# A change to a kernel

A Trainium2 kernel in raw Bass. Each change is traced through the code before it is run; then its result is given, and at the end why.

## The inputs

The reference program's inputs, by name, type and shape:

~~~text
x: float32 [256, 512]
src: int32 [4352]
dst: int32 [4352]
edge_weight: float32 [4352]
L0_gnn_W: float32 [512, 512]
L0_gnn_b: float32 [512]
L0_mix_W_qkv: float32 [512, 1536]
L0_mix_random_matrix: float32 [64, 32]
L0_mix_W_out: float32 [512, 512]
L0_mix_b_out: float32 [512]
L0_ffn_Wg: float32 [512, 8]
L0_ffn_bg: float32 [8]
L0_ffn_W1: float32 [8, 512, 64]
L0_ffn_b1: float32 [8, 64]
L0_ffn_W2: float32 [8, 64, 512]
L0_ffn_b2: float32 [8, 512]
L1_gnn_weight: float32 [512, 512]
L1_gnn_bias: float32 [512]
L1_mix_w_qkv: float32 [1536, 512]
L1_mix_b_qkv: float32 [1536]
L1_mix_w_proj: float32 [512, 512]
L1_mix_b_proj: float32 [512]
L1_mix_w_feat: float32 [256, 512]
L1_ffn_ln1_g: float32 [512]
L1_ffn_ln1_b: float32 [512]
L1_ffn_Wr: float32 [512, 64]
L1_ffn_codebook: float32 [64, 64]
L1_ffn_W1: float32 [64, 512, 64]
L1_ffn_b1: float32 [64, 64]
L1_ffn_W2: float32 [64, 64, 512]
L1_ffn_b2: float32 [64, 512]
L1_ffn_Ws1: float32 [512, 1024]
L1_ffn_bs1: float32 [1024]
L1_ffn_Ws2: float32 [1024, 512]
L1_ffn_bs2: float32 [512]
L1_ffn_ffln_g: float32 [512]
L1_ffn_ffln_b: float32 [512]
L1_ffn_Wf1: float32 [512, 64]
L1_ffn_bf1: float32 [64]
L1_ffn_Wf2: float32 [64, 512]
L1_ffn_bf2: float32 [512]
~~~

## The kernel

This version passes the check below. Parts that the changes do not touch are left out, as marked.

~~~python
from contextlib import ExitStack
import numpy as np
import concourse.bass as bass
from concourse import mybir
ALU = mybir.AluOpType
ACT = mybir.ActivationFunctionType
F32 = mybir.dt.float32
F32R = mybir.dt.float32r
F16 = mybir.dt.float16
I32 = mybir.dt.int32
U32 = mybir.dt.uint32
P = 128
T = 256
D = 512
NT = T // P
KT = D // P
EDGES = 4352
ET = EDGES // P
HEADS = 8
HD = D // HEADS
FD = HD // 2
E0 = 8
E1 = 64
DFF = 64
M1 = 256
SHARED_GROUPS = 2
GROUPS = SHARED_GROUPS + E1 * DFF // D
LN_EPS = 1e-5
NORM_EPS = 1e-6
DENOM_EPS = 1e-8
TEMP = 0.7
SHARED_SCALE = 0.25
LO_SCALE = 4096.0
HOTS = 4
TURN_AT, FOLD_AT, QUERY_AT, KEY_AT, VALUE_AT = 1, 3, 12, 15, 17
GNN_AT = VALUE_AT + NT * KT
SLOTS = 4
RAWS = 3
UNSPLIT = 2
V0, GNN0, OUT0, UP0, DOWN0, GNN1, K1, Q1, V1, PROJ1, FFN1 = range(11)
STATIC_AT = K1
def ffn1_blocks():
    order = [("up", 0)]
    for g in range(GROUPS):
        if g + 1 < GROUPS:
            order.append(("up", g + 1))
        order.append(("down", g))
    return order
FFN1_ORDER = ffn1_blocks()
BLOCKS = FFN1 + len(FFN1_ORDER)
def raw_index(i):
    return UNSPLIT + i + (1 if i >= STATIC_AT else 0)
RAW_STATIC = UNSPLIT + STATIC_AT
N_RAW = UNSPLIT + BLOCKS + 1
COL_B1_0, COL_LN_G, COL_LN_B, COL_FF_G, COL_FF_B, COL_BK, COL_BQ, COL_B1 = 0, 4, 8, 12, 16, 20, 24, 28
COL_BF1 = COL_B1 + 4 * GROUPS
COLS = COL_BF1 + 1
SM_R, SM_WG = 0, HD
SMALL = HD + KT * E0
ST_FEAT, ST_RF, ST_WF2 = 0, KT * M1, KT * (M1 + P)
ROW_GNN0, ROW_OUT0 = 3, 4
ROW_GNN1, ROW_PROJ1, ROW_V1, ROW_SH, ROW_F2 = 0, 1, 2, 3, 4
NORMS = (("ln0", 2), ("z", 2), ("ln1", 2), ("ln2", 2), ("ln4", 2), ("ln3", 2), ("ln5", 2))
LN = (("ln0", 2), ("ln1", 2), ("ln2", 2), ("ln3", 2), ("ln5", 2))
CUTS = (("ln0", 2), ("fold", 4), ("q", 1), ("k", 1), ("v", 2), ("adj", 2), ("pr", 2), ("kv", 1), ("z", 2), ("ln1", 2),
        ("ln2", 2), ("sup", 2), ("k1", 2), ("q1", 2), ("kp", 1), ("v1", 2), ("qp", 1), ("kv1", 2), ("y1", 2),
        ("ln4", 2), ("ln5", 2), ("f1", 2))
SERIES = {
    "bn": LN, "mv": LN, "var": LN, "rstd": LN, "xn": NORMS,
    "turned": tuple(n for n in NORMS if n[0] != "ln3"), "hi": CUTS, "lo": CUTS, "affine": (("ln4", 4), ("ln5", 4)), "affine2": (("ln4", 4), ("ln5", 4)),
    "f": (("q", 1), ("k", 1), ("g", 2), ("kv", 2), ("k1", 4), ("q1", 4), ("v1", 2)),
    "done": (("fold", 4), ("q", 1), ("k", 1), ("v", 2), ("g", 2), ("kv", 1), ("agg0", 2), ("z", 2), ("o", 2),
             ("lg0", 1), ("s", 2), ("k1", 2), ("q1", 2), ("v1", 2), ("agg1", 2), ("kv1", 2),
             ("ksum1", 1), ("den1", 1), ("p1", 2), ("r", 1), ("lg1", 1)),
}
def series(name):
    stage, _, what = name.rpartition("_")
    before = 0
    for other, times in SERIES.get(what, ()):
        if other == stage:
            return f"all_{what}", before
        before += times
    return name, 0
def nth(name, n):
    return series(name)[1] + n
def last_use(i):
    if i < FFN1:
        return (("v_done", 2), ("g_done", 2), ("o_done", 2), ("ffn0_up", 2),
                ("ffn0_out", 2), ("s_done", 2), ("k1_done", 2), ("q1_done", 2), ("v1_done", 2), ("p1_done", 2))[i]
    kind, g = FFN1_ORDER[i - FFN1]
    return f"ffn1_{kind}", 2 * g + 2
def gnn_kernel(nc, x, src, dst, ew, stream, cols, small, bg, rows0, rows1, codebook, b2_0, b2_1, out):
    with ExitStack() as ctx:
        def sb(name, shape, dt=F32):
            return ctx.enter_context(nc.sbuf_tensor(name, shape, dt))
        sems = {}
        def sem(name):
            name = series(name)[0]
            if name not in sems:
                sems[name] = ctx.enter_context(nc.semaphore(name))
            return sems[name]
        bank = [ctx.enter_context(nc.psum_tensor(f"bank{i}", [P, 512], F32)) for i in range(8)]
        raw = sb("raw", [P, RAWS, 2048])
        w_hi = [sb(f"w_hi{i}", [P, 2048], F32R) for i in range(SLOTS)]
        w_lo = [sb(f"w_lo{i}", [P, 2048], F32R) for i in range(SLOTS)]
        st_hi = sb("static_hi", [P, 2048], F32R)
        st_lo = sb("static_lo", [P, 2048], F32R)
        xs = sb("xs", [P, NT, D])
        base = sb("base", [P, NT, D])
# ... lines 110 to 113 left out
        v_lo = sb("v_lo", [P, 1024], F32R)
        pr_hi = sb("proj_hi", [P, 1024], F32R)
        pr_lo = sb("proj_lo", [P, 1024], F32R)
        wide_hi = sb("wide_hi", [P, 2048], F32R)
        wide_lo = sb("wide_lo", [P, 2048], F32R)
        qf_hi = sb("qf_hi", [P, 512], F32R)
        qf_lo = sb("qf_lo", [P, 512], F32R)
        kf_hi = sb("kf_hi", [P, 512], F32R)
        kf_lo = sb("kf_lo", [P, 512], F32R)
        fa = sb("fa", [P, 1024])
        fb = sb("fb", [P, 1024])
        adj_hi = sb("adj_hi", [P, 2, 512], F32R)
        adj_lo = sb("adj_lo", [P, 2, 512], F32R)
        sel = sb("sel", [P, E1 * DFF], F16)
        rows = sb("rows", [P, 5, D])
        colsb = sb("colsb", [P, COLS])
        smr = sb("small_raw", [P, SMALL])
        b2s = sb("b2s", [E1, D])
        cbs = sb("cbs", [64, E1])
        bgs = sb("bgs", [P, E0])
        ident = sb("ident", [P, P])
        iota = sb("iota", [P, T])
        blockmask = sb("blockmask", [P, 256])
        edge_i = sb("edge_i", [P, 2, ET], I32)
        edge_f = sb("edge_f", [P, 2, ET])
        ewf = sb("ewf", [P, ET])
        ew_hi = sb("ew_hi", [P, ET], F32R)
        ew_lo = sb("ew_lo", [P, ET])
        ones = sb("ones", [P, 2], F32R)
        ones32 = sb("ones32", [P, 2])
# ... lines 144 to 157 left out
        rden = sb("rden", [P, 2, 8])
        lg = sb("logits", [P, NT, E1])
        pe_ = sb("expl", [P, NT, E0])
        top = sb("top", [P, NT, 8])
        topi = sb("topi", [P, NT, 8], U32)
        topf = sb("topf", [P, NT, 8])
        wk = sb("wk", [P, NT, 8])
        comb = sb("comb", [P, NT, P])
        comb2 = xn[:, 1, 0:NT * P].rearrange("p (n e) -> p n e", n=NT)
        combT = blockmask
        combT16 = iota[:, 0:T // 2].bitcast(F16)
        rT = xn[0:64, 0, 0:T]
        f1_hi, f1_lo = pr_hi, pr_lo
        iota2 = smr[:, 0:64].bitcast(F16)
        deg = sb("deg", [P, NT])
        degr = sb("degr", [P, NT])
        block = ctx.enter_context(nc.Block())
        hots = (adj_hi[:, :, :].rearrange("p a b -> p (a b)"), adj_lo[:, :, :].rearrange("p a b -> p (a b)"),
                pr_hi[:, :], pr_lo[:, :])
        def flat(t):
            return t[:, :, :].rearrange("p a b -> p (a b)")
        def f32(ap):
            return ap.bitcast(F32)
        def tile_of(t, tt):
            return t[:, :].rearrange("p (k t) -> p k t", k=KT)[:, :, tt * P:(tt + 1) * P]
        def tile_of_bank(b):
            return bank[b][:, :].rearrange("p (k t) -> p k t", k=KT)
        def folded(t, n, h):
            return t[:, :].rearrange("p (m c) -> p m c", m=KT)[:, 2 * h:2 * h + 2, n * T:(n + 1) * T]
        @block.sync
        def _(sp):
            sp.dma_start(edge_i[:, 0, :], src).then_inc(sem("src_in"), 16)
            for tt in range(NT):
                sp.dma_start(xs[:, tt, :], x[tt * P:(tt + 1) * P, :]).then_inc(sem(f"x{tt}_in"), 16)
            def load(r):
                if r >= RAWS + UNSPLIT:
                    sp.wait_ge(sem("raw_used"), r - RAWS - UNSPLIT + 1)
                elif r >= RAWS:
                    sp.wait_ge(sem("fold_done"), nth("fold_done", 2 * (r - RAWS) + 2))
                sp.dma_start(raw[:, r % RAWS, :], stream[r]).then_inc(sem(f"raw_in{r % RAWS}"), 16)
            sp.dma_start(smr[:, :], small).then_inc(sem("small_in"), 16)
            load(0)
            sp.dma_start(bgs[:, :], bg[0, :].partition_broadcast(P)).then_inc(sem("bg_in"), 16)
            load(1)
            sp.dma_start(colsb[:, :], cols).then_inc(sem("cols_in"), 16)
            sp.dma_start(rows[:, 3:5, :], rows0.partition_broadcast(P)).then_inc(sem("rows0_in"), 16)
            load(2)
            sp.dma_start(b2s[0:E0, :], b2_0).then_inc(sem("b2_0_in"), 16)
            sp.dma_start(cbs[:, :], codebook).then_inc(sem("codebook_in"), 16)
            sp.dma_start(rows[:, 0:3, :], rows1[0:3, :].partition_broadcast(P)).then_inc(sem("rows1_in"), 16)
            for r in range(3, N_RAW):
                load(r)
                if r == 13:
                    sp.wait_ge(sem("ffn0_out"), 2)
                    sp.dma_start(b2s[:, :], b2_1).then_inc(sem("b2_1_in"), 16)
                    sp.dma_start(rows[:, 3:5, :], rows1[3:5, :].partition_broadcast(P)).then_inc(sem("rows2_in"), 16)
            for tt in range(NT):
                sp.wait_ge(sem("y_done"), nth("y_done", tt + 1))
                sp.dma_start(out[tt * P:(tt + 1) * P, :], xs[:, tt, :]).then_inc(sem("stored"), 16)
            sp.wait_ge(sem("stored"), 16 * NT)
        @block.gpsimd
        def _(pool):
            pool.memset(mhalf[:, :], -0.5).then_inc(sem("mhalf_made"), 1)
            pool.memset(ident[:, :], 0.0).then_inc(sem("zeroed"), 1)
            pool.iota(iota[:, :], [[1, T]], 0, 0, allow_small_or_imprecise_dtypes=True).then_inc(sem("iota_made"), 1)
            pool.wait_ge(sem("zeroed"), 1)
            pool.affine_select(out=ident[:, :], in_=ident[:, :], compare_op=ALU.not_equal, fill=1.0, base=0,
                               pattern=[[-1, P]], channel_multiplier=1).then_inc(sem("ident_made"), 1)
            def rsqrt(tag):
                pool.wait_ge(sem("mhalf_made"), 1)
                for tt in range(NT):
                    pool.wait_ge(sem(f"{tag}_var"), nth(f"{tag}_var", tt + 1))
                    pool.tensor_tensor(rstd[:, tt:tt + 1], ve[:, tt:tt + 1], mhalf[:, 0:1],
                                       ALU.pow).then_inc(sem(f"{tag}_rstd"), 1)
            rsqrt("ln0")
            pool.iota(pcol[:, 0:1], [[0, 1]], 0, 1, allow_small_or_imprecise_dtypes=True).then_inc(sem("pidx_made"), 1)
            pool.iota(blockmask[:, :], [[1, 4], [0, HD]], 0, 0,
                      allow_small_or_imprecise_dtypes=True).then_inc(sem("heads_made"), 1)
            pool.iota(sel[:, :], [[1, E1], [0, DFF]], 0, 0,
                      allow_small_or_imprecise_dtypes=True).then_inc(sem("experts_made"), 1)
            pool.wait_ge(sem("rows0_in"), 16)
            for tt in range(NT):
                pool.wait_ge(sem(f"x{tt}_in"), 16)
                pool.tensor_tensor(base[:, tt, :], xs[:, tt, :], rows[:, ROW_OUT0, :],
                                   ALU.add).then_inc(sem("base0"), 1)
            def base1():
                pool.wait_ge(sem("rows1_in"), 16)
                for n, row in enumerate((ROW_GNN1, ROW_PROJ1)):
                    for tt in range(NT):
                        if n == 0:
                            pool.wait_ge(sem("x2"), tt + 1)
                        else:
                            pool.wait_ge(sem("base1"), tt + 1)
                        pool.tensor_tensor(base[:, tt, :], (base if n else xs)[:, tt, :], rows[:, row, :],
                                           ALU.add).then_inc(sem("base1"), 1)
            def base2():
                pool.wait_ge(sem("rows2_in"), 16)
                for tt in range(NT):
                    pool.wait_ge(sem("ln3_xn"), nth("ln3_xn", tt + 1))
                    pool.tensor_tensor(base[:, tt, :], xs[:, tt, :], fa[:, tt * D:(tt + 1) * D],
                                       ALU.add).then_inc(sem("base2"), 1)
                for tt in range(NT):
                    pool.wait_ge(sem("base2"), tt + 1)
                    pool.tensor_tensor(base[:, tt, :], base[:, tt, :], rows[:, ROW_F2, :],
                                       ALU.add).then_inc(sem("base2"), 1)
            def low(i):
                pool.wait_ge(sem("hi_cut"), i + 1)
                pool.tensor_tensor(w_lo[i % SLOTS][:, :], raw[:, raw_index(i) % RAWS, :],
                                   f32(w_hi[i % SLOTS][:, :]), ALU.subtract).then_inc(sem("raw_used"), 1)
            def low_static():
                pool.wait_ge(sem("static_hi_cut"), 1)
                pool.tensor_tensor(st_lo[:, :], raw[:, RAW_STATIC % RAWS, :], f32(st_hi[:, :]),
                                   ALU.subtract).then_inc(sem("raw_used"), 1)
            for i in range(BLOCKS):
                if i == STATIC_AT:
                    low_static()
                if i == 6:
                    pool.wait_ge(sem("fold_done"), nth("fold_done", 4))
                    pool.iota(iota2[:, :], [[0, 2], [1, E1]], 0, 0,
                              allow_small_or_imprecise_dtypes=True).then_inc(sem("iota2_made"), 1)
                    rsqrt("ln1")
                if i == 7:
                    rsqrt("ln2")
                    base1()
                if i == 13:
# ... lines 283 to 287 left out
                    base2()
                low(i)
            rsqrt("ln5")
            for tt in range(NT):
                pool.wait_ge(sem("hmoe"), tt + 1)
# ... lines 293 to 295 left out
        def weights_ready(eng, i):
            eng.wait_ge(sem("raw_used"), raw_index(i) - UNSPLIT + 1)
        @block.tensor
        def _(pe):
            def mm3(o, a_hi, a_lo, b_hi, b_lo, first, last):
                pe.matmul(o, a_hi, b_hi, start=first, stop=False)
                pe.matmul(o, a_hi, b_lo, start=False, stop=False)
                return pe.matmul(o, a_lo, b_hi, start=False, stop=last)
            def grouped(o, parts, late, event, n, last=True):
                for k, (a_hi, a_lo, b_hi, b_lo) in enumerate(parts):
                    pe.matmul(o, a_hi, b_hi, start=(k == 0), stop=False)
                    if late == "a":
                        pe.matmul(o, a_hi, b_lo, start=False, stop=False)
                    else:
                        pe.matmul(o, a_lo, b_hi, start=False, stop=False)
                pe.wait_ge(sem(event), nth(event, n))
                for k, (a_hi, a_lo, b_hi, b_lo) in enumerate(parts):
                    x, y = (a_lo, b_hi) if late == "a" else (a_hi, b_lo)
                    ins = pe.matmul(o, x, y, start=False, stop=(last and k == len(parts) - 1))
                return ins
            def turn(tag, tt, halved=False):
                pe.wait_ge(sem(f"{tag}_xn"), nth(f"{tag}_xn", tt + 1))
                for kt in range(KT):
                    b = bank[(4 if halved and kt >= KT // 2 else 6) + tt]
                    ins = pe.transpose(b[:, kt * P:(kt + 1) * P], xn[:, tt, kt * P:(kt + 1) * P], ident[:, :])
                ins.then_inc(sem(f"{tag}_turned"), 1)
            def tokens_out(tag, banks, i, tt, kts=range(KT)):
                weights_ready(pe, i)
                for kt in kts:
                    a = slice(kt * T + tt * P, kt * T + (tt + 1) * P)
                    b = slice(kt * D, (kt + 1) * D)
                    ins = mm3(bank[banks[tt]][:, :], xT_hi[:, a], xT_lo[:, a], w_hi[i % SLOTS][:, b],
                              w_lo[i % SLOTS][:, b], kt == 0, kt == KT - 1)
                    if kt == KT - 1:
                        ins.then_inc(sem(tag), 1)
# ... lines 331 to 343 left out
            def fold(n, m):
                pe.wait_ge(sem("small_in"), 16)
                pe.wait_ge(sem(f"raw_in{n}"), 16)
                for kt in range(KT):
                    a = slice(kt * D + m * P, kt * D + (m + 1) * P)
                    o = bank[2 + 2 * n + m // 2][:, (m % 2) * T + kt * HD:(m % 2) * T + (kt + 1) * HD]
                    ins = pe.matmul(o, raw[:, n, a], smr[:, SM_R:SM_R + HD], start=True, stop=True)
                if m % 2 == 1:
                    ins.then_inc(sem("fold_done"), 1)
            def query(m):
                pe.wait_ge(sem("ln0_lo"), nth("ln0_lo", 2))
                pe.wait_ge(sem("fold_lo"), nth("fold_lo", 2))
                for kt in range(KT):
                    a = slice(kt * 512 + m * P, kt * 512 + (m + 1) * P)
                    b = slice(kt * T, (kt + 1) * T)
                    ins = mm3(bank[2][:, m * T:(m + 1) * T], wide_hi[:, a], wide_lo[:, a], xT_hi[:, b], xT_lo[:, b],
                              kt == 0, kt == KT - 1)
                if m == 1:
                    ins.then_inc(sem("q_done"), 1)
            def key(tt):
                pe.wait_ge(sem("fold_lo"), nth("fold_lo", 4))
                for kt in range(KT):
                    a = slice(kt * T + tt * P, kt * T + (tt + 1) * P)
                    b = slice(kt * 512 + T, kt * 512 + 2 * T)
                    ins = mm3(bank[3][:, tt * T:(tt + 1) * T], xT_hi[:, a], xT_lo[:, a], wide_hi[:, b],
                              wide_lo[:, b], kt == 0, kt == KT - 1)
                if tt == 1:
                    ins.then_inc(sem("k_done"), 1)
            def tokens_after(tag, o, i, tt, t_hi, t_lo, split):
                weights_ready(pe, i)
                pe.wait_ge(sem(f"{split}_hi"), nth(f"{split}_hi", tt + 1))
                parts = [(t_hi[:, kt * T + tt * P:kt * T + (tt + 1) * P], t_lo[:, kt * T + tt * P:kt * T + (tt + 1) * P],
                          w_hi[i % SLOTS][:, kt * D:(kt + 1) * D], w_lo[i % SLOTS][:, kt * D:(kt + 1) * D])
                         for kt in range(KT)]
                grouped(o, parts, "a", f"{split}_lo", tt + 1).then_inc(sem(tag), 1)
# ... lines 379 to 416 left out
            def aggregate(tag, banks, part):
                for tt in range(NT):
                    for h in range(2):
                        a = slice(part * T + tt * P, part * T + (tt + 1) * P)
                        b = slice(h * D, (h + 1) * D)
                        ins = mm3(bank[banks[tt]][:, :], adj_hi[:, h, a], adj_lo[:, h, a], pr_hi[:, b], pr_lo[:, b],
                                  h == 0, h == 1)
                    ins.then_inc(sem(tag), 1)
            pe.wait_ge(sem("pr_lo"), nth("pr_lo", 2))
            aggregate("agg0_done", (0, 1), 0)
            pe.wait_ge(sem("kv_lo"), nth("kv_lo", 1))
# ... lines 428 to 444 left out
            def spread(tag, g, j, m0):
                if g > SHARED_GROUPS:
                    pe.wait_ge(sem(f"{tag}_scaled"), nth(f"{tag}_scaled", 2 * g - 1 + j))
                for mm in range(2):
                    m = m0 + 2 * j + mm
                    ins = pe.matmul(bank[6 + j][:, mm * T:(mm + 1) * T], sel[:, m * P:(m + 1) * P],
                                    combT16[:, :], start=True, stop=True)
                ins.then_inc(sem(f"{tag}_spread"), 1)
            def up_half(tag, i, g, j):
                weights_ready(pe, i)
                if g:
                    pe.wait_ge(sem(f"{tag}_act"), nth(f"{tag}_act", 4 * g - 2 + 2 * j))
                for mm in range(2):
                    for kt in range(KT):
                        a = slice(kt * D + (2 * j + mm) * P, kt * D + (2 * j + mm + 1) * P)
                        b = slice(kt * T, (kt + 1) * T)
                        ins = mm3(bank[2 + j][:, mm * T:(mm + 1) * T], w_hi[i % SLOTS][:, a],
                                  w_lo[i % SLOTS][:, a], xT_hi[:, b], xT_lo[:, b], kt == 0, kt == KT - 1)
                ins.then_inc(sem(f"{tag}_up"), 1)
            def up(tag, i, routed, g, m0):
                for j in range(2):
                    up_half(tag, i, g, j)
                    if routed:
                        spread(tag, g, j, m0)
            def down_part(i, g, tt, m, first):
                a = slice((g % 2) * 1024 + m * T + tt * P, (g % 2) * 1024 + m * T + (tt + 1) * P)
                b = slice(m * D, (m + 1) * D)
                return mm3(bank[tt][:, :], wide_hi[:, a], wide_lo[:, a], w_hi[i % SLOTS][:, b],
                           w_lo[i % SLOTS][:, b], first and m == 0, False)
            def down(tag, i, g):
                weights_ready(pe, i)
                for j in range(2):
                    pe.wait_ge(sem(f"{tag}_act_lo"), nth(f"{tag}_act_lo", 2 * g + j + 1))
                    for m in (2 * j, 2 * j + 1):
                        for tt in range(NT):
                            ins = down_part(i, g, tt, m, g == 0)
                    ins.then_inc(sem(f"{tag}_down"), 1)
            def last_down(tag, i, g, b2_in, experts):
                weights_ready(pe, i)
                pe.wait_ge(sem(b2_in), 16)
                for tt in range(NT):
                    for m in range(KT):
                        if tt == 0 and m % 2 == 0:
                            pe.wait_ge(sem(f"{tag}_act_lo"), nth(f"{tag}_act_lo", 2 * g + m // 2 + 1))
                        down_part(i, g, tt, m, g == 0)
                    if tt == 0:
                        pe.wait_ge(sem(f"comb{tag[-1]}_T"), 1)
                    pe.matmul(bank[tt][:, :], combT[0:experts, tt * P:(tt + 1) * P], b2s[0:experts, :], start=False,
                              stop=True).then_inc(sem(f"{tag}_out"), 1)
            for tt in range(NT):
                turn("ln1", tt)
                pe.wait_ge(sem("ln1_full"), tt + 1)
                for kt in range(KT):
                    a = slice(kt * T + tt * P, kt * T + (tt + 1) * P)
                    b = slice(SM_WG + kt * E0, SM_WG + (kt + 1) * E0)
                    ins = pe.matmul(bank[4][:, 8 + tt * 8:16 + tt * 8], fb[:, a], smr[:, b], start=(kt == 0),
                                    stop=(kt == KT - 1))
            ins.then_inc(sem("lg0_done"), 1)
            pe.wait_ge(sem("ln1_lo"), nth("ln1_lo", 2))
            pe.wait_ge(sem("x1"), 2)
            up_half("ffn0", UP0, 0, 0)
            for tt in range(NT):
                pe.wait_ge(sem("comb0"), tt + 1)
                ins = pe.transpose(bank[5][:, tt * P:(tt + 1) * P], comb[:, tt, :], ident[:, :])
            ins.then_inc(sem("comb0_turned"), 1)
            up_half("ffn0", UP0, 0, 1)
            pe.wait_ge(sem("comb0_16"), 1)
            pe.wait_ge(sem("sel_made"), 1)
            for j in range(2):
                spread("ffn0", 0, j, 0)
            last_down("ffn0", DOWN0, 0, "b2_0_in", E0)
            pe.wait_ge(sem("x2"), 1)
            for tt in range(NT):
                turn("ln2", tt)
                tokens_after("s_done", bank[tt][:, :], GNN1, tt, xT_hi, xT_lo, "ln2")
            def turned_out(tag, banks, i):
                weights_ready(pe, i)
                for m in range(KT):
                    for kt in range(KT):
                        a = slice(kt * D + m * P, kt * D + (m + 1) * P)
                        b = slice(kt * T, (kt + 1) * T)
                        ins = mm3(bank[banks[m // 2]][:, (m % 2) * T:(m % 2 + 1) * T], w_hi[i % SLOTS][:, a],
                                  w_lo[i % SLOTS][:, a], xT_hi[:, b], xT_lo[:, b], kt == 0, kt == KT - 1)
                    if m % 2 == 1:
                        ins.then_inc(sem(tag), 1)
            turned_out("k1_done", (2, 3), K1)
            turned_out("q1_done", (4, 5), Q1)
            def features(n, name, b):
                pe.wait_ge(sem(f"{name}_lo"), nth(f"{name}_lo", 2))
                for tt in range(NT):
                    for kt in range(KT):
                        a = slice(n * 1024 + kt * T + tt * P, n * 1024 + kt * T + (tt + 1) * P)
                        f = slice(ST_FEAT + kt * M1, ST_FEAT + (kt + 1) * M1)
                        ins = mm3(bank[b][:, tt * M1:(tt + 1) * M1], wide_hi[:, a], wide_lo[:, a], st_hi[:, f],
                                  st_lo[:, f], kt == 0, kt == KT - 1)
                ins.then_inc(sem(f"{name}_feat"), 1)
            def norms(name, sq, c):
                pe.wait_ge(sem(f"{name}_sum"), 2)
                for tt in range(NT):
                    ins = pe.matmul(bank[7][:, c + tt:c + tt + 1], sq[:, tt * P:(tt + 1) * P], ones32[:, 0:1],
                                    start=True, stop=True)
                ins.then_inc(sem(f"{name}_norm"), 1)
            pe.wait_ge(sem("raw_used"), RAW_STATIC - UNSPLIT + 1)
# ... lines 548 to 565 left out
            for m in range(2):
# ... lines 567 to 572 left out
                for tt in range(NT):
                    a = slice(tt * M1 + m * P, tt * M1 + (m + 1) * P)
                    pe.matmul(bank[7][:, 16 + 2 * m:18 + 2 * m], kf_hi[:, a], ones[:, :], start=(tt == 0), stop=False)
                    ins = pe.matmul(bank[7][:, 16 + 2 * m:18 + 2 * m], kf_lo[:, a], ones[:, :], start=False,
# ... lines 577 to 580 left out
            for kt in range(KT):
                for m in range(2):
                    a = slice(m * D + kt * P, m * D + (kt + 1) * P)
                    b = slice(m * T, (m + 1) * T)
                    ins = mm3(bank[4 + kt // 2][:, (kt % 2) * T:(kt % 2 + 1) * T], xT_hi[:, a], xT_lo[:, a],
                              qf_hi[:, b], qf_lo[:, b], m == 0, m == 1)
                if kt % 2 == 1:
                    ins.then_inc(sem("y1_turned"), 1)
            pe.wait_ge(sem("ks1_lo"), nth("ks1_lo", 1))
            for tt in range(NT):
                for m in range(2):
                    a = slice(m * T + tt * P, m * T + (tt + 1) * P)
                    ins = mm3(bank[7][:, 24 + 2 * tt:26 + 2 * tt], qf_hi[:, a], qf_lo[:, a], ks_hi[:, m, 0:2],
                              ks_lo[:, m, 0:2], m == 0, m == 1)
            ins.then_inc(sem("den1_done"), 1)
            weights_ready(pe, PROJ1)
            pe.wait_ge(sem("y1_lo"), nth("y1_lo", 2))
            for tt in range(NT):
                for kt in range(KT):
                    a = slice(kt * T + tt * P, kt * T + (tt + 1) * P)
                    b = slice(kt * D, (kt + 1) * D)
                    ins = mm3(bank[2 + tt][:, :], v_hi[:, a], v_lo[:, a], w_hi[PROJ1 % SLOTS][:, b],
                              w_lo[PROJ1 % SLOTS][:, b], kt == 0, kt == KT - 1)
                ins.then_inc(sem("p1_done"), 1)
            def router_and_f(tag, b, t0, t1, split, n):
                pe.wait_ge(sem(f"{split}_hi"), nth(f"{split}_hi", n))
                parts = [(st_hi[:, ST_RF + kt * P:ST_RF + (kt + 1) * P], st_lo[:, ST_RF + kt * P:ST_RF + (kt + 1) * P],
                          xT_hi[:, kt * T + t0:kt * T + t1], xT_lo[:, kt * T + t0:kt * T + t1]) for kt in range(KT)]
                grouped(bank[b][:, t0:t1], parts, "b", f"{split}_lo", n).then_inc(sem(tag), 1)
            for tt in range(NT):
                turn("ln4", tt, True)
            router_and_f("r_done", 4, 0, T, "ln4", 2)
            for n, (kind, g) in enumerate(FFN1_ORDER):
                routed = g >= SHARED_GROUPS
                if kind == "up":
                    if g == 0:
                        up_half("ffn1", FFN1 + n, g, 0)
                        pe.wait_ge(sem("codebook_in"), 16)
                        pe.wait_ge(sem("rT"), 1)
                        for tt in range(NT):
                            ins = pe.matmul(bank[5][:, tt * E1:(tt + 1) * E1], rT[:, tt * P:(tt + 1) * P], cbs[:, :],
                                            start=True, stop=True)
                        ins.then_inc(sem("lg1_done"), 1)
                        up_half("ffn1", FFN1 + n, g, 1)
                        continue
                    if g == SHARED_GROUPS:
                        pe.wait_ge(sem("comb1_16"), 1)
                    up("ffn1", FFN1 + n, routed, g, 4 * (g - SHARED_GROUPS))
                    if g == SHARED_GROUPS - 1:
                        for tt in range(NT):
                            pe.wait_ge(sem("comb1"), tt + 1)
                            ins = pe.transpose(bank[4][:, tt * P:(tt + 1) * P], comb[:, tt, :], ident[:, :])
                        ins.then_inc(sem("comb1_turned"), 1)
                elif g < GROUPS - 1:
                    down("ffn1", FFN1 + n, g)
                else:
                    last_down("ffn1", FFN1 + n, g, "b2_1_in", E1)
            for tt in range(NT):
                turn("ln5", tt, True)
            for tt in range(NT):
                router_and_f("f1_done", 2 + tt, tt * P, (tt + 1) * P, "ln5", tt + 1)
            for tt in range(NT):
                pe.wait_ge(sem("f1_lo"), nth("f1_lo", tt + 1))
                a = slice(tt * P, (tt + 1) * P)
                f = slice(ST_WF2, ST_WF2 + D)
                mm3(bank[6 + tt][:, :], f1_hi[64:P, a], f1_lo[64:P, a], st_hi[64:P, f], st_lo[64:P, f], True,
                    True).then_inc(sem("f2_done"), 1)
        @block.scalar
        def _(act):
            act.dma_start(edge_i[:, 1, :], dst).then_inc(sem("dst_in"), 16)
            act.dma_start(ewf[:, :], ew).then_inc(sem("ew_in"), 16)
            act.wait_ge(sem("mhalf_made"), 1)
            act.activation(warm[:, :], mhalf[:, :], ACT.Exp)
            def high_block(i):
                r = raw_index(i)
                act.wait_ge(sem(f"raw_in{r % RAWS}"), nth(f"raw_in{r % RAWS}", 16 * (r // RAWS + 1)))
                if i >= SLOTS:
                    event, n = last_use(i - SLOTS)
                    act.wait_ge(sem(event), nth(event, n))
                act.activation(w_hi[i % SLOTS][:, :], raw[:, r % RAWS, :], ACT.Copy).then_inc(sem("hi_cut"), 1)
            def high_static():
                r = RAW_STATIC
                act.wait_ge(sem(f"raw_in{r % RAWS}"), nth(f"raw_in{r % RAWS}", 16 * (r // RAWS + 1)))
                act.activation(st_hi[:, :], raw[:, r % RAWS, :], ACT.Copy).then_inc(sem("static_hi_cut"), 1)
            def high(tag, o, i, wait, n, scale=1.0):
                act.wait_ge(sem(wait), nth(wait, n))
                act.activation(o, i, ACT.Copy, scale=scale).then_inc(sem(f"{tag}_hi"), 1)
            def high_turned(tag, o, tt):
                high(tag, tile_of(o, tt), tile_of_bank(6 + tt), f"{tag}_turned", tt + 1)
            def affine_high(tag, g, b, tt):
                act.wait_ge(sem(f"{tag}_turned"), nth(f"{tag}_turned", tt + 1))
                for kt in range(KT // 2, KT):
                    act.activation(fb[:, kt * T + tt * P:kt * T + (tt + 1) * P],
                                   bank[4 + tt][:, kt * P:(kt + 1) * P], ACT.Identity, scale=colsb[:, g + kt:g + kt + 1],
                                   bias=colsb[:, b + kt:b + kt + 1]).then_inc(sem(f"{tag}_affine2"), 1)
                act.wait_ge(sem(f"{tag}_affine2"), nth(f"{tag}_affine2", 2 * tt + 2))
                high(tag, tile_of(xT_hi, tt), tile_of(fb, tt), f"{tag}_affine", 2 * tt + 2)
            def high_fold(n, h):
                high("fold", folded(wide_hi, n, h), bank[2 + 2 * n + h][:, :].rearrange("p (m c) -> p m c", m=2),
                     "fold_done", 2 * n + h + 1)
            def elu_exp(name, i, o):
                act.wait_ge(sem(f"{name}_min"), nth(f"{name}_min", 1))
                act.activation(o, i, ACT.Exp).then_inc(sem(f"{name}_exp"), 1)
# ... lines 684 to 725 left out
            def hidden(tag, func, g, col):
                for j in range(2):
                    act.wait_ge(sem(f"{tag}_up"), nth(f"{tag}_up", 2 * g + j + 1))
                    if g:
                        act.wait_ge(sem(f"{tag}_scaled"), nth(f"{tag}_scaled", 2 * g - 1 + j))
                    for mm in range(2):
                        c = col + 4 * g + 2 * j + mm
                        act.activation(fa[:, j * 512 + mm * T:j * 512 + (mm + 1) * T],
                                       bank[2 + j][:, mm * T:(mm + 1) * T], func,
                                       bias=colsb[:, c:c + 1]).then_inc(sem(f"{tag}_act"), 1)
# ... lines 736 to 757 left out
            for tt in range(NT):
                act.wait_ge(sem("k1_feat"), 1)
                act.activation(fb[:, 512 + tt * M1:512 + (tt + 1) * M1], bank[6][:, tt * M1:(tt + 1) * M1], ACT.Exp,
                               bias=nrm[:, 0, tt:tt + 1]).then_inc(sem("kp"), 1)
            high("kp", kf_hi[:, :], fb[:, 512:1024], "kp", 2, M1 ** -0.5)
            high_block(11)
            act.wait_ge(sem("q1_nb"), 1)
            act.wait_ge(sem("q1_feat"), 1)
            for tt in range(NT):
                act.activation(fb[:, tt * M1:(tt + 1) * M1], bank[2][:, tt * M1:(tt + 1) * M1], ACT.Exp,
                               bias=nrm[:, 1, tt:tt + 1]).then_inc(sem("qp"), 1)
            for tt in range(NT):
                high("v1", v_hi[:, tt * D:(tt + 1) * D], xn[:, tt, :], "v1_f", tt + 1)
            high_block(12)
            high("qp", qf_hi[:, :], bank[3][:, :], "qp_turned", 1, M1 ** -0.5)
            for m in range(2):
                high("kv1", xT_hi[:, m * D:(m + 1) * D], bank[(6, 2)[m]][:, :], "kv1_done", m + 1)
            for h in range(2):
                high("y1", v_hi[:, h * 512:(h + 1) * 512], bank[4 + h][:, :], "y1_turned", h + 1)
            high_block(13)
            for tt in range(NT):
                affine_high("ln4", COL_LN_G, COL_LN_B, tt)
            act.wait_ge(sem("r_done"), nth("r_done", 1))
            act.activation(rT[:, :], bank[4][0:64, 0:T], ACT.Copy).then_inc(sem("rT"), 1)
# ... lines 782 to 787 left out
            for n, (kind, g) in enumerate(FFN1_ORDER):
                if kind == "up":
                    hidden("ffn1", ACT.Silu, g, COL_B1)
                if FFN1 + n + SLOTS < BLOCKS:
                    high_block(FFN1 + n + SLOTS)
            for tt in range(NT):
                affine_high("ln5", COL_FF_G, COL_FF_B, tt)
            for tt in range(NT):
                a = slice(tt * P, (tt + 1) * P)
                act.wait_ge(sem("f1_done"), tt + 1)
                act.activation(fb[64:P, a], bank[2 + tt][64:P, a], ACT.Silu,
                               bias=colsb[64:P, COL_BF1:COL_BF1 + 1]).then_inc(sem("f1_silu"), 1)
                high("f1", f1_hi[64:P, a], fb[64:P, a], "f1_silu", tt + 1)
        @block.vector
        def _(dve):
            def stats(tag, tile, tt, event, n):
                dve.wait_ge(sem(event), nth(event, n))
                dve.bn_stats(st[:, tt, :], tile).then_inc(sem(f"{tag}_bn"), 1)
                dve.wait_ge(sem(f"{tag}_bn"), nth(f"{tag}_bn", tt + 1))
                dve.bn_aggr(mv[:, tt, :], st[:, tt, :]).then_inc(sem(f"{tag}_mv"), 1)
                dve.wait_ge(sem(f"{tag}_mv"), nth(f"{tag}_mv", tt + 1))
                if tag == "ln3":
                    dve.tensor_scalar(ve2[:, tt:tt + 1], mv[:, tt, 1:2], 1.0 + LN_EPS, LN_EPS * LN_EPS, ALU.mult,
                                      ALU.add).then_inc(sem("normed_var"), 1)
                dve.tensor_scalar(ve[:, tt:tt + 1], mv[:, tt, 1:2], LN_EPS, None, ALU.add)\
                   .then_inc(sem(f"{tag}_var"), 1)
            def normalize(tag, tile, tt, out):
                dve.wait_ge(sem(f"{tag}_rstd"), nth(f"{tag}_rstd", tt + 1))
                dve.tensor_scalar(out, tile, mv[:, tt, 0:1], rstd[:, tt:tt + 1], ALU.subtract,
                                  ALU.mult).then_inc(sem(f"{tag}_xn"), 1)
            def low(tag, o, i, hi, n=1):
                dve.wait_ge(sem(f"{tag}_hi"), nth(f"{tag}_hi", n))
                dve.tensor_tensor(o, i, f32(hi), ALU.subtract).then_inc(sem(f"{tag}_lo"), 1)
            def low_turned(tag, lo, hi, tt):
                low(tag, tile_of(lo, tt), tile_of_bank(6 + tt), tile_of(hi, tt), tt + 1)
            x_tiles = [xs[:, tt, :] for tt in range(NT)]
            xn_tiles = [xn[:, tt, :] for tt in range(NT)]
# ... lines 825 to 842 left out
            def low_fold(n, h):
                low("fold", folded(wide_lo, n, h), bank[2 + 2 * n + h][:, :].rearrange("p (m c) -> p m c", m=2),
                    folded(wide_hi, n, h), 2 * n + h + 1)
            def graph_bias(tt):
                dve.wait_ge(sem("g_done"), nth("g_done", tt + 1))
                dve.tensor_tensor(fa_tiles[tt], bank[6 + tt][:, :], rows[:, ROW_GNN0, :],
                                  ALU.add).then_inc(sem("g_f"), 1)
# ... lines 850 to 936 left out
            for tt in range(NT):
                dve.wait_ge(sem("agg0_done"), nth("agg0_done", tt + 1))
                dve.wait_ge(sem("base0"), tt + 1)
                dve.scalar_tensor_tensor(out=base[:, tt, :], in0=bank[tt][:, :], scalar=degr[:, tt:tt + 1],
                                         in1=base[:, tt, :], op0=ALU.mult, op1=ALU.add).then_inc(sem("mixed0"), 1)
            dve.wait_ge(sem("pidx_made"), 1)
            dve.tensor_copy(pcol[0:64, 2:3], pcol[0:64, 0:1])
# ... lines 944 to 948 left out
            for tt in range(NT):
                dve.wait_ge(sem("o_done"), nth("o_done", tt + 1))
                dve.wait_ge(sem("mixed0"), tt + 1)
                dve.tensor_tensor(xs[:, tt, :], bank[2 + tt][:, :], base[:, tt, :], ALU.add).then_inc(sem("x1"), 1)
                stats("ln1", x_tiles[tt], tt, "x1", tt + 1)
# ... lines 954 to 957 left out
            def select(n, tt, k):
                w = (E0, E1)[n]
                dve.max(top[:, tt, :], lg[:, tt, 0:w]).then_inc(sem(f"top{n}"), 1)
                dve.wait_ge(sem(f"top{n}"), nth(f"top{n}", tt + 1))
                dve.tensor_scalar(wk[:, tt, 0:1], top[:, tt, 0:1], -1.0, None, ALU.mult).then_inc(sem(f"negmax{n}"), 1)
                dve.max_index(topi[:, tt, :], top[:, tt, :], lg[:, tt, 0:w]).then_inc(sem(f"topi{n}"), 1)
                dve.wait_ge(sem(f"topi{n}"), nth(f"topi{n}", tt + 1))
                dve.tensor_copy(topf[:, tt, 0:k], topi[:, tt, 0:k]).then_inc(sem(f"topf{n}"), 1)
            def spread_halves(n, b):
                dve.wait_ge(sem(f"comb{n}_turned"), nth(f"comb{n}_turned", 1))
                dve.tensor_scalar(combT16[64:P, :], b[64:P, 0:T], LO_SCALE, None, ALU.mult)\
                   .then_inc(sem(f"comb{n}_hi"), 1)
                dve.tensor_copy(combT16[0:64, :], b[0:64, 0:T])
                dve.wait_ge(sem(f"comb{n}_hi"), nth(f"comb{n}_hi", 1))
                dve.scalar_tensor_tensor(out=combT16[64:P, :], in0=b[64:P, 0:T], scalar=LO_SCALE,
                                         in1=combT16[64:P, :], op0=ALU.mult, op1=ALU.subtract)\
                   .then_inc(sem(f"comb{n}_16"), 1)
                dve.tensor_copy(combT[0:64, :], b[0:64, 0:T]).then_inc(sem(f"comb{n}_T"), 1)
# ... lines 976 to 1025 left out
            def negative_norms(n, name):
                dve.wait_ge(sem(f"{name}_norm"), 1)
                dve.tensor_scalar(nrm[:, n, 0:2], bank[7][:, 8 * n:8 * n + 2], -0.5, None,
                                  ALU.mult).then_inc(sem(f"{name}_nb"), 1)
# ... lines 1030 to 1047 left out
            def low_scaled(tag, lo, i, hi):
                dve.wait_ge(sem(f"{tag}_hi"), nth(f"{tag}_hi", 1))
                dve.scalar_tensor_tensor(out=lo, in0=i, scalar=M1 ** -0.5, in1=f32(hi), op0=ALU.mult,
                                         op1=ALU.subtract).then_inc(sem(f"{tag}_lo"), 1)
# ... lines 1052 to 1081 left out
            def affine(tag, g, b, tt):
                dve.wait_ge(sem(f"{tag}_turned"), nth(f"{tag}_turned", tt + 1))
                for kt in range(KT // 2):
                    dve.tensor_scalar(fb[:, kt * T + tt * P:kt * T + (tt + 1) * P],
                                      bank[6 + tt][:, kt * P:(kt + 1) * P], colsb[:, g + kt:g + kt + 1],
                                      colsb[:, b + kt:b + kt + 1], ALU.mult, ALU.add).then_inc(sem(f"{tag}_affine"), 1)
# ... lines 1088 to 1099 left out
            for tt in range(NT):
                low("ln4", tile_of(xT_lo, tt), tile_of(fb, tt), tile_of(xT_hi, tt), tt + 1)
            for tt in range(NT):
                normalize("ln3", x_tiles[tt], tt, fa_tiles[tt])
            dve.wait_ge(sem("lg1_done"), nth("lg1_done", 1))
            dve.tensor_scalar(lg[:, :, :], bank[5][:, 0:NT * E1].rearrange("p (t e) -> p t e", t=NT), 1.0 / TEMP,
                              None, ALU.mult).then_inc(sem("lg1"), 1)
            dve.wait_ge(sem("lg1"), 1)
# ... lines 1108 to 1127 left out
            for tt in range(NT):
                dve.wait_ge(sem("ffn1_out"), tt + 1)
                dve.scalar_tensor_tensor(out=fa_tiles[tt], in0=rows[:, ROW_SH, :], scalar=SHARED_SCALE,
                                         in1=bank[tt][:, :], op0=ALU.mult, op1=ALU.add).then_inc(sem("hmoe"), 1)
                stats("ln5", fa_tiles[tt], tt, "hmoe", tt + 1)
                if tt == 1:
                    affine("ln5", COL_FF_G, COL_FF_B, 0)
                normalize("ln5", fa_tiles[tt], tt, xn_tiles[tt])
            low("ln5", tile_of(xT_lo, 0), tile_of(fb, 0), tile_of(xT_hi, 0), 1)
            affine("ln5", COL_FF_G, COL_FF_B, 1)
            low("ln5", tile_of(xT_lo, 1), tile_of(fb, 1), tile_of(xT_hi, 1), 2)
            for tt in range(NT):
                a = slice(tt * P, (tt + 1) * P)
                low("f1", f1_lo[64:P, a], fb[64:P, a], f1_hi[64:P, a], tt + 1)
            for tt in range(NT):
                dve.wait_ge(sem("f2_done"), tt + 1)
                dve.wait_ge(sem("base3"), tt + 1)
                dve.tensor_tensor(xs[:, tt, :], bank[6 + tt][:, :], base[:, tt, :], ALU.add).then_inc(sem("y_done"), 1)
def blocks_of(m):
    return m.reshape(KT, P, -1).transpose(1, 0, 2).reshape(P, -1)
def kernel(**inputs):
    import concourse.bacc as bacc
    from concourse.bass_utils import run_bass_kernel_spmd
    w = {k: np.asarray(v) for k, v in inputs.items()}
    qkv0, qkv1 = w["L0_mix_W_qkv"], w["L1_mix_w_qkv"]
    blocks = [
        qkv0[:, 0:D].T, qkv0[:, D:2 * D].T, qkv0[:, 2 * D:], w["L0_gnn_W"].T, w["L0_mix_W_out"],
        w["L0_ffn_W1"].transpose(1, 0, 2).reshape(D, D), w["L0_ffn_W2"].reshape(D, D), w["L1_gnn_weight"],
        qkv1[0:D].T, qkv1[D:2 * D].T, qkv1[2 * D:].T, w["L1_mix_w_proj"].T,
    ]
    ws1, ws2, w1, w2 = w["L1_ffn_Ws1"], w["L1_ffn_Ws2"], w["L1_ffn_W1"], w["L1_ffn_W2"]
    for kind, g in FFN1_ORDER:
        if g < SHARED_GROUPS:
            blocks.append(ws1[:, g * D:(g + 1) * D] if kind == "up" else ws2[g * D:(g + 1) * D])
        else:
            e = slice((g - SHARED_GROUPS) * D // DFF, (g - SHARED_GROUPS + 1) * D // DFF)
            blocks.append(w1[e].transpose(1, 0, 2).reshape(D, D) if kind == "up" else w2[e].reshape(D, D))
    static = np.zeros((P, 2048), np.float32)
    static[:, ST_FEAT:ST_RF] = blocks_of(w["L1_mix_w_feat"].T)
    static[:, ST_RF:ST_WF2] = blocks_of(np.concatenate([w["L1_ffn_Wr"], w["L1_ffn_Wf1"]], 1))
    static[64:P, ST_WF2:ST_WF2 + D] = w["L1_ffn_Wf2"]
    packed = [blocks_of(b) for b in blocks]
    packed.insert(RAW_STATIC, static)
    cols = np.zeros((P, COLS), np.float32)
    for at, v in ((COL_B1_0, w["L0_ffn_b1"]), (COL_LN_G, w["L1_ffn_ln1_g"]), (COL_LN_B, w["L1_ffn_ln1_b"]),
                  (COL_FF_G, w["L1_ffn_ffln_g"]), (COL_FF_B, w["L1_ffn_ffln_b"]), (COL_BK, w["L1_mix_b_qkv"][0:D]),
                  (COL_BQ, w["L1_mix_b_qkv"][D:2 * D]), (COL_B1, w["L1_ffn_bs1"]), (COL_B1 + 8, w["L1_ffn_b1"])):
        v = v.reshape(-1, P).T
        cols[:, at:at + v.shape[1]] = v
    cols[64:P, COL_BF1] = w["L1_ffn_bf1"]
    small = np.zeros((P, SMALL), np.float32)
    small[0:HD, 0:FD] = small[HD:P, FD:HD] = w["L0_mix_random_matrix"]
    small[:, SM_WG:] = blocks_of(w["L0_ffn_Wg"])
    arrays = {
        "x": w["x"], "src": w["src"].reshape(P, ET), "dst": w["dst"].reshape(P, ET),
        "ew": w["edge_weight"].reshape(P, ET), "stream": np.stack(packed), "cols": cols, "small": small,
        "bg": w["L0_ffn_bg"].reshape(1, E0),
        "rows0": np.stack([w["L0_gnn_b"], w["L0_mix_b_out"]]),
        "rows1": np.stack([w["L1_gnn_bias"], w["L1_mix_b_proj"], w["L1_mix_b_qkv"][2 * D:], w["L1_ffn_bs2"],
                           w["L1_ffn_bf2"]]),
        "codebook": w["L1_ffn_codebook"].T, "b2_0": w["L0_ffn_b2"], "b2_1": w["L1_ffn_b2"],
    }
    arrays = {k: np.ascontiguousarray(v) for k, v in arrays.items()}
    nc = bacc.Bacc("TRN2", target_bir_lowering=False, num_devices=1)
    aps = {k: nc.dram_tensor(k, v.shape, mybir.dt.from_np(v.dtype), kind="ExternalInput").ap()
           for k, v in arrays.items()}
    out = nc.dram_tensor("out", (T, D), F32, kind="ExternalOutput").ap()
    gnn_kernel(nc, out=out, **aps)
    r = run_bass_kernel_spmd(nc, [arrays], core_ids=[0])
    return r.results[0]["out"]
~~~

## The check

Each version is built for the chip and then run in the instruction-level simulator with its race detector on. The run must end, and the outputs must be finite and agree with the reference within bounds. A version can fail by a data race, a semaphore race, a deadlock, NaN or inf, wrong values, a read of memory that it has not written, or a refusal by the build. The simulator fills memory that was never written with NaN and refuses most reads of bytes that still belong to an earlier tile.

## Change 1, to the kernel above

~~~diff
--- before.py
+++ after.py
@@ -57,14 +57,14 @@
 COLS = COL_BF1 + 1
 SM_R, SM_WG = 0, HD
 SMALL = HD + KT * E0
-ST_FEAT, ST_RF, ST_WF2 = 0, KT * M1, KT * (M1 + P)
+ST_FEAT, ST_RF = 0, KT * M1
 ROW_GNN0, ROW_OUT0 = 3, 4
 ROW_GNN1, ROW_PROJ1, ROW_V1, ROW_SH, ROW_F2 = 0, 1, 2, 3, 4
 NORMS = (("ln0", 2), ("z", 2), ("ln1", 2), ("ln2", 2), ("ln4", 2), ("ln3", 2), ("ln5", 2))
 LN = (("ln0", 2), ("ln1", 2), ("ln2", 2), ("ln3", 2), ("ln5", 2))
 CUTS = (("ln0", 2), ("fold", 4), ("q", 1), ("k", 1), ("v", 2), ("adj", 2), ("pr", 2), ("kv", 1), ("z", 2), ("ln1", 2),
         ("ln2", 2), ("sup", 2), ("k1", 2), ("q1", 2), ("kp", 1), ("v1", 2), ("qp", 1), ("kv1", 2), ("y1", 2),
-        ("ln4", 2), ("ln5", 2), ("f1", 2))
+        ("ln4", 2), ("ln5", 2))
 SERIES = {
     "bn": LN, "mv": LN, "var": LN, "rstd": LN, "xn": NORMS,
     "turned": tuple(n for n in NORMS if n[0] != "ln3"), "hi": CUTS, "lo": CUTS, "affine": (("ln4", 4), ("ln5", 4)), "affine2": (("ln4", 4), ("ln5", 4)),
@@ -89,7 +89,7 @@
                 ("ffn0_out", 2), ("s_done", 2), ("k1_done", 2), ("q1_done", 2), ("v1_done", 2), ("p1_done", 2))[i]
     kind, g = FFN1_ORDER[i - FFN1]
     return f"ffn1_{kind}", 2 * g + 2
-def gnn_kernel(nc, x, src, dst, ew, stream, cols, small, bg, rows0, rows1, codebook, b2_0, b2_1, out):
+def gnn_kernel(nc, x, src, dst, ew, stream, cols, small, bg, rows0, rows1, codebook, b2_0, b2_1, wf2, out):
     with ExitStack() as ctx:
         def sb(name, shape, dt=F32):
             return ctx.enter_context(nc.sbuf_tensor(name, shape, dt))
@@ -128,7 +128,7 @@
         rows = sb("rows", [P, 5, D])
         colsb = sb("colsb", [P, COLS])
         smr = sb("small_raw", [P, SMALL])
-        b2s = sb("b2s", [E1, D])
+        b2s = sb("b2s", [P, D])
         cbs = sb("cbs", [64, E1])
         bgs = sb("bgs", [P, E0])
         ident = sb("ident", [P, P])
@@ -167,7 +167,6 @@
         combT = blockmask
         combT16 = iota[:, 0:T // 2].bitcast(F16)
         rT = xn[0:64, 0, 0:T]
-        f1_hi, f1_lo = pr_hi, pr_lo
         iota2 = smr[:, 0:64].bitcast(F16)
         deg = sb("deg", [P, NT])
         degr = sb("degr", [P, NT])
@@ -203,13 +202,14 @@
             sp.dma_start(rows[:, 3:5, :], rows0.partition_broadcast(P)).then_inc(sem("rows0_in"), 16)
             load(2)
             sp.dma_start(b2s[0:E0, :], b2_0).then_inc(sem("b2_0_in"), 16)
+            sp.dma_start(b2s[64:P, :], wf2).then_inc(sem("wf2_in"), 16)
             sp.dma_start(cbs[:, :], codebook).then_inc(sem("codebook_in"), 16)
             sp.dma_start(rows[:, 0:3, :], rows1[0:3, :].partition_broadcast(P)).then_inc(sem("rows1_in"), 16)
             for r in range(3, N_RAW):
                 load(r)
                 if r == 13:
                     sp.wait_ge(sem("ffn0_out"), 2)
-                    sp.dma_start(b2s[:, :], b2_1).then_inc(sem("b2_1_in"), 16)
+                    sp.dma_start(b2s[0:E1, :], b2_1).then_inc(sem("b2_1_in"), 16)
                     sp.dma_start(rows[:, 3:5, :], rows1[3:5, :].partition_broadcast(P)).then_inc(sem("rows2_in"), 16)
             for tt in range(NT):
                 sp.wait_ge(sem("y_done"), nth("y_done", tt + 1))
@@ -313,6 +313,9 @@
                     x, y = (a_lo, b_hi) if late == "a" else (a_hi, b_lo)
                     ins = pe.matmul(o, x, y, start=False, stop=(last and k == len(parts) - 1))
                 return ins
+            def keep_clock(n, b, operand):
+                for _ in range(n):
+                    pe.matmul(bank[b][:, :], operand[:, 0:P], operand[:, 0:512], start=True, stop=True)
             def turn(tag, tt, halved=False):
                 pe.wait_ge(sem(f"{tag}_xn"), nth(f"{tag}_xn", tt + 1))
                 for kt in range(KT):
@@ -491,7 +494,9 @@
                         pe.wait_ge(sem(f"comb{tag[-1]}_T"), 1)
                     pe.matmul(bank[tt][:, :], combT[0:experts, tt * P:(tt + 1) * P], b2s[0:experts, :], start=False,
                               stop=True).then_inc(sem(f"{tag}_out"), 1)
-            for tt in range(NT):
+            pe.wait_ge(sem("mixed0"), 1)
+            for tt in range(NT):
+                keep_clock((7, 4)[tt], 0, adj_hi[:, 0, :])
                 turn("ln1", tt)
                 pe.wait_ge(sem("ln1_full"), tt + 1)
                 for kt in range(KT):
@@ -508,6 +513,7 @@
                 ins = pe.transpose(bank[5][:, tt * P:(tt + 1) * P], comb[:, tt, :], ident[:, :])
             ins.then_inc(sem("comb0_turned"), 1)
             up_half("ffn0", UP0, 0, 1)
+            keep_clock(4, 0, adj_hi[:, 0, :])
             pe.wait_ge(sem("comb0_16"), 1)
             pe.wait_ge(sem("sel_made"), 1)
             for j in range(2):
@@ -609,6 +615,7 @@
                 grouped(bank[b][:, t0:t1], parts, "b", f"{split}_lo", n).then_inc(sem(tag), 1)
             for tt in range(NT):
                 turn("ln4", tt, True)
+                keep_clock((10, 8)[tt], 0, st_hi[:, :])
             router_and_f("r_done", 4, 0, T, "ln4", 2)
             for n, (kind, g) in enumerate(FFN1_ORDER):
                 routed = g >= SHARED_GROUPS
@@ -635,16 +642,16 @@
                     down("ffn1", FFN1 + n, g)
                 else:
                     last_down("ffn1", FFN1 + n, g, "b2_1_in", E1)
-            for tt in range(NT):
-                turn("ln5", tt, True)
+            turn("ln5", 0, True)
+            keep_clock(10, 0, st_hi[:, :])
+            turn("ln5", 1, True)
             for tt in range(NT):
                 router_and_f("f1_done", 2 + tt, tt * P, (tt + 1) * P, "ln5", tt + 1)
-            for tt in range(NT):
-                pe.wait_ge(sem("f1_lo"), nth("f1_lo", tt + 1))
-                a = slice(tt * P, (tt + 1) * P)
-                f = slice(ST_WF2, ST_WF2 + D)
-                mm3(bank[6 + tt][:, :], f1_hi[64:P, a], f1_lo[64:P, a], st_hi[64:P, f], st_lo[64:P, f], True,
-                    True).then_inc(sem("f2_done"), 1)
+            pe.wait_ge(sem("wf2_in"), 16)
+            for tt in range(NT):
+                pe.wait_ge(sem("f1_silu"), tt + 1)
+                pe.matmul(bank[6 + tt][:, :], fb[64:P, tt * P:(tt + 1) * P], b2s[64:P, :], start=True,
+                          stop=True).then_inc(sem("f2_done"), 1)
         @block.scalar
         def _(act):
             act.dma_start(edge_i[:, 1, :], dst).then_inc(sem("dst_in"), 16)
@@ -797,7 +804,6 @@
                 act.wait_ge(sem("f1_done"), tt + 1)
                 act.activation(fb[64:P, a], bank[2 + tt][64:P, a], ACT.Silu,
                                bias=colsb[64:P, COL_BF1:COL_BF1 + 1]).then_inc(sem("f1_silu"), 1)
-                high("f1", f1_hi[64:P, a], fb[64:P, a], "f1_silu", tt + 1)
         @block.vector
         def _(dve):
             def stats(tag, tile, tt, event, n):
@@ -1137,9 +1143,6 @@
             affine("ln5", COL_FF_G, COL_FF_B, 1)
             low("ln5", tile_of(xT_lo, 1), tile_of(fb, 1), tile_of(xT_hi, 1), 2)
             for tt in range(NT):
-                a = slice(tt * P, (tt + 1) * P)
-                low("f1", f1_lo[64:P, a], fb[64:P, a], f1_hi[64:P, a], tt + 1)
-            for tt in range(NT):
                 dve.wait_ge(sem("f2_done"), tt + 1)
                 dve.wait_ge(sem("base3"), tt + 1)
                 dve.tensor_tensor(xs[:, tt, :], bank[6 + tt][:, :], base[:, tt, :], ALU.add).then_inc(sem("y_done"), 1)
@@ -1164,8 +1167,7 @@
             blocks.append(w1[e].transpose(1, 0, 2).reshape(D, D) if kind == "up" else w2[e].reshape(D, D))
     static = np.zeros((P, 2048), np.float32)
     static[:, ST_FEAT:ST_RF] = blocks_of(w["L1_mix_w_feat"].T)
-    static[:, ST_RF:ST_WF2] = blocks_of(np.concatenate([w["L1_ffn_Wr"], w["L1_ffn_Wf1"]], 1))
-    static[64:P, ST_WF2:ST_WF2 + D] = w["L1_ffn_Wf2"]
+    static[:, ST_RF:ST_RF + KT * P] = blocks_of(np.concatenate([w["L1_ffn_Wr"], w["L1_ffn_Wf1"]], 1))
     packed = [blocks_of(b) for b in blocks]
     packed.insert(RAW_STATIC, static)
     cols = np.zeros((P, COLS), np.float32)
@@ -1186,6 +1188,7 @@
         "rows1": np.stack([w["L1_gnn_bias"], w["L1_mix_b_proj"], w["L1_mix_b_qkv"][2 * D:], w["L1_ffn_bs2"],
                            w["L1_ffn_bf2"]]),
         "codebook": w["L1_ffn_codebook"].T, "b2_0": w["L0_ffn_b2"], "b2_1": w["L1_ffn_b2"],
+        "wf2": w["L1_ffn_Wf2"],
     }
     arrays = {k: np.ascontiguousarray(v) for k, v in arrays.items()}
     nc = bacc.Bacc("TRN2", target_bir_lowering=False, num_devices=1)
~~~

### Trace

1. The hunks in order.
   - Constants: `ST_WF2` goes, and `("f1", 2)` leaves `CUTS`.
   - Signature: `wf2` is added.
   - `b2s` goes from [64, 512] to [128, 512] F32, and the aliases `f1_hi, f1_lo` go.
   - sync: a new DMA fills `b2s[64:P, :]` and increments `wf2_in`. The `b2_1` DMA narrows to `b2s[0:E1, :]`.
   - tensor: `keep_clock` writes bank 0. It is called 7 and 4 times around the ln1 turns (after a wait on `mixed0` >= 1), 4 times in ffn0, 10 and 8 times after the ln4 turns, and 10 times between the ln5 turns.
   - tensor tail: the split f2 product becomes one F32 matmul of `fb[64:P]` and `b2s[64:P]` into bank 6+tt, waiting on `wf2_in` and `f1_silu`.
   - scalar and vector: the f1 high and low cuts go.
   - Host: Wf2 leaves `static` and becomes input `wf2`.

2. Does the removed series entry shift any count? `series` adds the times of the stages before the named one. `("f1", 2)` was last in `CUTS`, so ln5 keeps its base, and `ln5_hi` and `ln5_lo` thresholds are unchanged. The producers of `f1_hi` and `f1_lo` go together with their waits: the ACT `high`, the DVE `low`, and the PE wait on `f1_lo`. `f1_silu` and `f1_done` are in no series table, so they stay plain semaphores. No printed line still names `ST_WF2`, `f1_hi` or `f1_lo`.

3. Does the larger `b2s` take more space? A row is 512*4 = 2048 bytes per partition in both shapes. SBUF is allocated by bytes on every partition, so 64 rows already cost the same range. There is no growth. `wf2_in` is one more semaphore against the Trainium skill's 256 per core (the overview page). The printed names run to roughly 150 even with an allowance for hidden ones, though the exact total cannot be formed.

4. Who writes `b2s[64:P, :]`, and can another DMA overwrite it? `wf2` is 64 x 512, as the old host line `static[64:P, ST_WF2:ST_WF2 + D] = w["L1_ffn_Wf2"]` shows. `b2_0` writes partitions 0 to 7, and `b2_1` now writes 0 to 63 after `ffn0_out` >= 2. All are disjoint from 64 to 127. `last_down` reads `b2s[0:experts, :]`, that is 8 or 64 partitions. The PE waits on `wf2_in` for 16, the full increment of its only DMA.

5. Static block: ST_RF = 1024 and KT*P = 512, so the slice is 1024 to 1536, the same width as the old `ST_RF:ST_WF2`. Columns 1536 to 2047 are zeros from `np.zeros`. `router_and_f` ends at column 1536, so it reads the same data.

6. Does the first `keep_clock(7, 0, adj_hi[:, 0, :])` collide with a reader of bank 0? `aggregate("agg0_done", (0, 1), 0)` fills bank 0. DVE reads it in the tt = 0 `scalar_tensor_tensor`, which increments `mixed0` to 1 on completion. The new `pe.wait_ge(sem("mixed0"), 1)` stands before both calls. The tt = 1 read is of bank 1, which `keep_clock` never touches, so a threshold of 1 suffices. PE lines 428 to 444 and DVE lines 944 to 948 are partly hidden. The o product lands in bank 2+tt, by the printed DVE read after `o_done`.

7. Can the wait on `mixed0` hang? DVE needs `agg0_done` and `base0` for it. PE issued the aggregation earlier, and `base0` comes from Pool after `x{tt}_in` and `rows0_in`. Neither depends on the ln1 turns. The wait is satisfiable, and only DVE increments that semaphore.

8. Operands: `adj_hi[:, 0, :]` is [128, 512] F32R, so the stationary operand is 128 columns and the moving one 512. The output is 512 fp32, exactly one bank. Is `adj_hi` still valid in ffn0? `aggregate` reads `part * T`, so layer 1 still needs the second half after ffn0, and the `adj` series has only its two cuts. Both halves are written, and `pr_lo`/`adj` waits precede the first aggregation on PE (partly hidden). The new access is only a read.

9. Does a filler spoil an accumulation? The third ffn0 call sits between `up_half("ffn0", UP0, 0, 1)`, whose output is bank 3, and `last_down`. `last_down` opens bank 0 with `first and m == 0`, so start is True for g = 0, and the filler's contents are discarded. The Trainium skill's PSUM page says matmul PSUM writes land in issue order, and a start overwrites and clears the bank's bits. No bank 0 group is open across the filler, since `up_half` and `spread` use banks 2, 3, 6 and 7.

10. ln4: after `turn("ln4", 0, True)` ten matmuls write bank 0 from `st_hi[:, 0:512]`. The PE waited `raw_used` for the static block before `features`, and that follows ACT's write of `st_hi`. Who last read bank 0? s_done data is cut by `sup`, and layer 1's aggregation banks are hidden. Its result feeds the residual through DVE before ln4 statistics, and `turn` waits for `ln4_xn`, so the printed structure orders such a read first. The exact lines are left out. The ffn1 down with g = 0 later opens bank 0 with start again, at m = 0 for tt = 0.

11. ln5: does the filler race with `hmoe`? DVE at tt = 0 reads `bank[0]`, increments `hmoe` to 1, and `stats` waits for that. Then come variance, the Pool rsqrt and `normalize`, which increments `ln5_xn`. `turn("ln5", 0, True)` waits for exactly that before the filler. The tt = 1 `hmoe` reads bank 1, possibly at the same time, and that is a different bank. Nothing printed later reads bank 0.

12. Tail product: with the `f1_lo` wait gone, is bank 6+tt free? It was read by DVE `affine("ln5", ..., tt)`. The chain for tt = 0 is affine, then `ln5_hi`, then `ln5_lo` value 1, then `f1_done` 1, then `f1_silu` 1, then the matmul. For tt = 1 it is the same with value 2. ACT's `affine_high` reads banks 4 and 5, not 6 or 7.

13. `fb[64:P, 0:128]` is written by the Silu activation for tt = 0 and `fb[64:P, 128:256]` for tt = 1, and nothing rewrites them. The earlier affine readers of the same columns finished by `ln5_hi`/`ln5_lo`. DVE may still write tile 1's columns while the tile 0 matmul runs, but those start at column 128. Both operands are F32 starting at partition 64, with K = 64, 128 stationary columns and 512 output columns. The contraction equals the old split one, at full F32.

14. Does the last DVE add still have its order? It waits `f2_done` tt+1 and `base3` tt+1. `f2_done` is still incremented once per tt, now by the single matmul. The removed DVE lows gave `xs` no ordering that the add needs.

15. No fault is found. The riskiest new access is the ln5 filler's write of bank 0 beside DVE's `hmoe` reads, closed by `turn("ln5", 0, True)` waiting on `ln5_xn`. Residual risk lies in hidden users of bank 0 before ln1 and ln4. The forecast is a pass.

Verdict before the run: it passes the check (chance of passing: 88 in 100).

### Result

The version passed the check.

## Why change 1 passed

A near version failed with a data race:

~~~text
PsumBankConflict: PSUM bank conflict (core 0): PE WRITE(bank0) and the earlier DVE READ(bank0) both use PSUM bank 0, partitions 0-31, and nothing orders them: the earlier instruction is DVE instruction #159 and engine PE is only synchronized with DVE instructions through #158.
[cut]
~~~

From that version to this one:

~~~diff
--- before.py
+++ after.py
@@ -495,4 +495,5 @@
                     pe.matmul(bank[tt][:, :], combT[0:experts, tt * P:(tt + 1) * P], b2s[0:experts, :], start=False,
                               stop=True).then_inc(sem(f"{tag}_out"), 1)
+            pe.wait_ge(sem("mixed0"), 1)
             for tt in range(NT):
                 keep_clock((7, 4)[tt], 0, adj_hi[:, 0, :])
~~~

The easiest place to break was the first `keep_clock` loop trip. `aggregate("agg0_done", (0, 1), 0)` leaves a result in bank 0. DVE reads it with `in0=bank[tt][:, :]` at tt = 0 and then increments `mixed0`. The seven filler matmuls write bank 0 before `turn("ln1", tt)`, so that turn's wait on `ln1_xn` comes too late to protect the read. What protects it is `pe.wait_ge(sem("mixed0"), 1)`, placed before the loop. One increment is enough, because the tt = 1 read uses bank 1 and the filler writes only bank 0.

The near version lacks only that wait. Its message names a PE write of bank 0 against the earlier DVE read, with PE synchronized only through DVE instruction #158 while the reader is #159. The reader is likely the tt = 0 `scalar_tensor_tensor`; the message gives no source line. The rule comes from the message: two engines' accesses to one bank on the same partitions need an order. The Trainium skill's PSUM page agrees: a TensorE write overlapping a VectorE read of one bank and quadrant raises `PSUM_COLLISION`. Neither version has been run on a chip (not run).

The trace in hindsight. Step 6 decided it: it found the bank 0 reader, the wait and the reason that 1 suffices. Step 13 is false where it says "DVE may still write tile 1's columns while the tile 0 matmul runs". PE issues both `router_and_f` calls before either tail matmul, and the second waits for the second `ln5_lo`, which DVE reaches only after `affine("ln5", COL_FF_G, COL_FF_B, 1)`. ACT's Silu for tile 1 is what may still write there. Step 15 calls the ln5 filler riskiest; the near run points to the ln1 filler, the one placed ahead of its turn. Steps 6, 8 and 10 rested partly on left-out lines and step 3 on an estimated semaphore count. The pass settles these for the simulator and the build only.

To carry over. When filler matmuls that write a PSUM bank are added, find each other engine's last access to that bank, read or write, and check that PE is ordered after its completion (here by a wait) before the first filler, not merely in a helper called after it.
